# A change to a kernel

A Trainium2 kernel in raw Bass. Each change is traced through the code before it is run; then its result is given, and at the end why.

## The inputs

The reference program's inputs, by name, type and shape:

~~~text
x: float32 [4, 512, 512]
ctx_512: float32 [4, 512, 128]
L0_xattn_W0: float32 [8, 128, 64]
L0_xattn_a_self0: float32 [8, 64]
L0_xattn_a_neigh0: float32 [8, 64]
L0_xattn_b0: float32 [8, 64]
L0_xattn_W1: float32 [8, 512, 64]
L0_xattn_a_self1: float32 [8, 64]
L0_xattn_a_neigh1: float32 [8, 64]
L0_xattn_b1: float32 [8, 64]
L0_ffn_gate_w: float32 [64, 512]
L0_ffn_gate_up_proj: float32 [64, 512, 384]
L0_ffn_down_proj: float32 [64, 192, 512]
L0_ffn_shared_gate_w: float32 [384, 512]
L0_ffn_shared_up_w: float32 [384, 512]
L0_ffn_shared_down_w: float32 [512, 384]
~~~

## The kernel

This version passes the check below. Parts that the changes do not touch are left out, as marked.

~~~python
from contextlib import ExitStack
import concourse.bass as bass
import concourse.mybir as mybir
F32 = mybir.dt.float32
U32 = mybir.dt.uint32
I32 = mybir.dt.int32
ALU = mybir.AluOpType
ACT = mybir.ActivationFunctionType
AX_X = mybir.AxisListType.X
RMAX = bass.bass_isa.ReduceOp.max
P = 128
B, N, D = 4, 512, 512
FIN, H, O = 128, 8, 64
T = B * N
NT = T // P
TB = N // P
KC = D // P
E, TOPK, CAP = 64, 6, 128
I = 192
IH = I // 2
SI = 2 * I
SC = SI // P
ROW = D + E
# ... lines 24 to 28 left out
HALF = T // 2
# ... lines 30 to 38 left out
def allocate(nc, ctx, k):
    def sb(name, shape, dt=F32):
        return ctx.enter_context(nc.sbuf_tensor(name, shape, dt))
    k.x = sb("x", [P, NT, D])
    k.ident = sb("ident", [P, P])
    k.ones = sb("ones", [P, P])
    k.flag = sb("flag", [1, 1], I32)
# ... lines 46 to 51 stand in the diff
        def sb(name, shape, dt=F32):
            return ctx.enter_context(nc.sbuf_tensor(name, shape, dt))
        def sem(name):
            return ctx.enter_context(nc.semaphore(name))
        w0 = sb("w0", [P, H * O])
        w1 = sb("w1", [P, KC, H * O])
        absw = sb("absw", [P, KC + 1, H * O])
        b0t = sb("b0t", [P, KC])
        b1bc = sb("b1bc", [P, H * O])
        nodes = sb("nodes", [P, NT, FIN])
        small = sb("small", [H, 5, O])
        bounds = sb("bounds", [H, 8])
        bounds_max = sb("bounds_max", [H, 4])
# ... lines 65 to 68 left out
        top = sb("top", [P, NT, 8])
        top_ix = sb("top_ix", [P, NT, 8], U32)
        node = sb("node", [P, NT], U32)
        node2 = sb("node2", [P, NT], U32)
        bn = sb("bn", [P, NT, 6])
        mv = sb("mv", [P, NT, 2])
# ... lines 75 to 90 stand in the diff
        x_in = [sem(f"x_in{b}") for b in range(B)]
        nodes_in = [sem(f"nodes_in{b}") for b in range(B)]
        w_in, small_in, w1_in = sem("w_in"), sem("small_in"), sem("w1_in")
        consts = sem("consts")
        vch = sem("vch")
        node_ready, node2_in = sem("node_ready"), sem("node2_in")
        node_stored = [sem(f"node_stored{j}") for j in range(2)]
# ... lines 98 to 105 stand in the diff
        raw_in, wT_done, wT_sb = sem("raw_in"), sem("wT_done"), sem("wT_sb")
        bank = k.psum
        GT, L1, L2 = bank[0], bank[1:3], bank[3:5]
        CS = bank[5:7]
        WT = bank[1:3]
        wt = []
        for c in range(KC):
            wt.append(([gate_raw[:, :].rearrange("e (p c) -> e c p", c=KC)[:, c, :]], E, k.gateT[:, c, :]))
        for c in range(KC):
            for g in range(2):
                wt.append(([raw[:, g * SC + s, :].rearrange("q (p c) -> q c p", c=KC)[:, c, :] for s in range(SC)],
                           P, k.upT[:, c, g * SI:(g + 1) * SI]))
        for s in range(SC):
            wt.append(([raw_down[:, c, s * P:(s + 1) * P] for c in range(KC)], P, k.downT[:, s, :]))
        with nc.Block() as block:
            @block.sync
            def _(sp):
                def load_nodes(b):
                    sp.dma_start(nodes[:, b * TB:(b + 1) * TB, :],
                                 a["ctx"][b * N:(b + 1) * N, :].rearrange("(t p) f -> p t f", p=P)).then_inc(nodes_in[b], 16)
# ... lines 126 to 135 left out
                for c in range(KC):
                    sp.dma_start(w1[:, c, :].rearrange("f (h o) -> f h o", h=H),
                                 a["W1"][:, c * P:(c + 1) * P, :].rearrange("h f o -> f h o")).then_inc(w1_in, 16)
                sp.dma_start(b1bc[:], a["b1"].rearrange("h o -> (h o)").rearrange("(u d) -> u d", u=1)
                             .broadcast_to([P, H * O])).then_inc(w1_in, 16)
# ... lines 141 to 148 left out
                sp.dma_start(raw[:, 0:SC, :], a["sh_gate"].rearrange("(s p) d -> p s d", p=P)).then_inc(raw_in, 16)
                sp.dma_start(raw[:, SC:2 * SC, :], a["sh_up"].rearrange("(s p) d -> p s d", p=P)).then_inc(raw_in, 16)
                sp.dma_start(raw_down[:], a["sh_down"].rearrange("(c p) s -> p c s", p=P)).then_inc(raw_in, 16)
                for b in range(B):
                    sp.wait_ge(z2_ready, (b + 1) * TB)
                    sp.dma_start(a[f"feat_dram{b}"].rearrange("(t p) d -> p t d", p=P),
                                 feat[:, b % 2]).then_inc(feat_out[b % 2], 16)
            @block.gpsimd
            def _(pool):
                nc.gpsimd.memset(k.ident[:], 0.0).then_inc(pch, 1)
                pool.wait_ge(pch, 1)
# ... lines 160 to 166 stand in the diff
                                   node[:, b * TB:(b + 1) * TB], allow_slow_non_contiguous=True).then_inc(node_stored[b % 2], 16)
                def node_of_node(b):
                    pool.wait_ge(node_stored[b % 2], 16 * (b // 2 + 1))
# ... lines 170 to 173 left out
                store_node(0)
                for b in range(B):
                    if b + 1 < B:
# ... lines 177 to 183 stand in the diff
                    if b:
                        pool.wait_ge(x2_ready, b * TB)
# ... lines 186 to 189 left out
                    for t in range(TB):
                        n = b * TB + t
                        pool.wait_ge(picked_in[t], 16 * (b + 1))
                        nc.gpsimd.tensor_tensor(k.x[:, n, :], k.x[:, n, :], picked[:, t, :], ALU.add).then_inc(x2_ready, 1)
                    if b == 2:
                        pool.wait_ge(bounds_ready, 1)
                        nc.gpsimd.partition_all_reduce(bounds_max[:, 0:3], bounds[:, 0:3], H, RMAX).then_inc(reduced, 1)
# ... lines 197 to 199 left out
            def _(pe):
                def first_layer(b):
# ... lines 202 to 204 left out
                    for t in range(TB):
                        last = nc.tensor.transpose(GT[:, t * P:(t + 1) * P], nodes[:, b * TB + t, :], k.ident[:])
                    last.then_inc(gT_done, 1)
                    pe.wait_ge(gT_sb, b + 1)
# ... lines 209 to 215 stand in the diff
                    for t in range(TB):
                        n = b * TB + t
                        if n >= 2:
                            pe.wait_ge(s2_ready, n - 1)
                        for c in range(KC):
                            if t == 0:
                                pe.wait_ge(h1_ready, b * KC + c + 1)
                            last = nc.tensor.matmul(L2[t % 2][:], h1T[:, b % 2, c, t * P:(t + 1) * P], w1[:, c, :],
                                                    start=(c == 0), stop=(c == KC - 1))
                        last.then_inc(l2_done, 1)
                pe.wait_ge(consts, 1)
# ... lines 227 to 229 left out
                for b in range(B):
                    if b + 1 < B:
# ... lines 232 to 240 left out
                for j, (parts, r, dst) in enumerate(wt):
                    if j >= 2:
                        pe.wait_ge(wT_sb, j - 1)
                    for q, src in enumerate(parts):
                        last = nc.tensor.transpose(WT[j % 2][:, q * r:(q + 1) * r], src, k.ident[0:r, 0:r])
                    last.then_inc(wT_done, 1)
            @block.scalar
            def _(act):
                def first_layer(b):
                    act.wait_ge(gT_done, b + 1)
                    if b >= 2:
                        act.wait_ge(l1_done, (b - 1) * KC)
                    nc.scalar.activation(ctxT[:, b % 2, :], GT[:], ACT.Copy).then_inc(gT_sb, 1)
                    for c in range(KC):
# ... lines 255 to 262 stand in the diff
                for b in range(B):
                    if b + 1 < B:
                        first_layer(b + 1)
                    for t in range(TB):
# ... lines 267 to 274 stand in the diff
                            act.wait_ge(w1_in, 16 * (KC + 1))
                            nc.scalar.activation(absw[:, t, :], w1[:, t, :], ACT.Abs).then_inc(absw_done, 1)
# ... lines 277 to 282 left out
                    if b == 2:
                        act.wait_ge(gT_done, B)
# ... lines 285 to 289 left out
            def _(dve):
                chain = [0]
                def link(ins):
                    chain[0] += 1
                    ins.then_inc(vch, 1)
                    dve.wait_ge(vch, chain[0])
                def first_layer(b):
# ... lines 297 to 319 stand in the diff
                        last = nc.vector.max(top[:, t, :], k.x[:, t, :])
                    link(last)
                    for t in range(b * TB, (b + 1) * TB):
                        last = nc.vector.max_index(top_ix[:, t, :], top[:, t, :], k.x[:, t, :])
                    link(last)
                    nc.vector.tensor_copy(node[:, b * TB:(b + 1) * TB], top_ix[:, b * TB:(b + 1) * TB, 0]).then_inc(node_ready, 1)
                def second_layer(b, moments):
                    for t in range(TB):
                        n = b * TB + t
                        for j in moments[t]:
# ... lines 330 to 336 stand in the diff
                first_layer(0)
                largest(0)
# ... lines 339 to 345 left out
                dve.wait_ge(bn_ready, NT)
                for t in range(NT):
                    last = nc.vector.bn_aggr(mv[:, t, :], bn[:, t, :])
                link(last)
                nc.vector.tensor_scalar(rstd[:], mv[:, :, 1], EPS, None, ALU.add).then_inc(var_ready, 1)
# ... lines 351 to 353 left out
                nc.vector.tensor_tensor(bounds[:, 0:1], bounds[:, 3:4], bounds[:, 4:5], ALU.add)
                nc.vector.tensor_tensor(bounds[:, 1:2], bounds[:, 5:6], bounds[:, 6:7], ALU.add)
# ... lines 356 to 361 left out
                dve.wait_ge(rstd_ready, 1)
# ... lines 363 to 386 left out
def general_block(nc, k, a):
    with ExitStack() as ctx:
        def sb(name, shape, dt=F32):
            return ctx.enter_context(nc.sbuf_tensor(name, shape, dt))
# ... lines 391 to 397 left out
        rstd = sb("g_rstd", [P, TB])
        mhalf = sb("g_mhalf", [P, TB])
        mask = sb("g_mask", [P, TB, N])
        inT = sb("g_inT", [P, KC, N])
        feat = sb("g_feat", [P, TB, H * O])
# ... lines 403 to 413 left out
        bank = k.psum
# ... lines 415 to 428 left out
        def load_weights(sp):
            sp.dma_start(w0[:, 0, :].rearrange("f (h o) -> f h o", h=H), a["W0"].rearrange("h f o -> f h o")).then_inc(loaded, 16)
# ... lines 431 to 433 left out
            for j, name in enumerate(("a_self0", "a_neigh0", "b0", "a_self1", "a_neigh1", "b1")):
                sp.dma_start(avec[:, j, :], a[name].rearrange("h o -> (h o)").rearrange("(u d) -> u d", u=1)
                             .broadcast_to([P, H * O])).then_inc(loaded, 16)
# ... lines 437 to 485 left out
        with nc.Fori(0, B) as b:
            def load(sp):
                sp.dma_start(xg[:], a["x"][bass.ds(b, 1)].rearrange("u (t p) d -> p (u t) d", p=P)).then_inc(nodes_in, 16)
                sp.dma_start(cg[:], a["ctx"][bass.ds(b * N, N), :].rearrange("(t p) f -> p t f", p=P)).then_inc(nodes_in, 16)
# ... lines 490 to 492 left out
            stage(vector=each(lambda t: nc.vector.bn_stats(bn[:, t, :], xg[:, t, :])),
                  tensor=each(lambda t: nc.tensor.transpose(bank[0][:, t * P:(t + 1) * P], cg[:, t, :], k.ident[:])))
            stage(vector=each(lambda t: nc.vector.bn_aggr(mv[:, t, :], bn[:, t, :])),
                  scalar=lambda: nc.scalar.activation(inT[:, 0, :], bank[0][:], ACT.Copy))
            stage(vector=lambda: nc.vector.tensor_scalar(rstd[:], mv[:, :, 1], EPS, None, ALU.add))
            stage(gpsimd=lambda: nc.gpsimd.tensor_tensor(rstd[:], rstd[:], mhalf[:], ALU.pow))
            stage(vector=each(lambda t: nc.vector.tensor_scalar(work[:, t, :], xg[:, t, :], mv[:, t, 0:1], rstd[:, t:t + 1],
                                                                ALU.subtract, ALU.mult)))
            stage(vector=lambda: nc.vector.tensor_scalar(flat(mask[:]), flat(work[:]), -1.0, 1.0, ALU.mult, ALU.add))
            stage(vector=lambda: nc.vector.tensor_scalar(flat(mask[:]), flat(mask[:]), MASK_VAL, None, ALU.mult))
            layer(1, w0, 0)
            stage(tensor=each(lambda q: nc.tensor.transpose(bank[q // TB][:, (q % TB) * P:(q % TB + 1) * P],
                                                            o[:, q % TB, (q // TB) * P:(q // TB + 1) * P], k.ident[:]), KC * TB))
            stage(scalar=each(lambda c: nc.scalar.activation(inT[:, c, :], bank[c][:], ACT.Copy), KC))
            layer(KC, w1, 3)
            stage(vector=lambda: nc.vector.tensor_tensor(k.x[:, bass.ds(b * TB, TB), :], xg[:], o[:], ALU.add))
def experts_block(nc, k, a):
    with ExitStack() as ctx:
        def sb(name, shape, dt=F32):
            return ctx.enter_context(nc.sbuf_tensor(name, shape, dt))
        def sem(name):
            return ctx.enter_context(nc.semaphore(name))
        bank = k.psum
        gateT, upT, downT = k.gateT, k.upT, k.downT
# ... lines 517 to 523 stand in the diff
        nmax = sb("nmax", [P, TB])
        lg = sb("lg", [P, TB, E])
        ex = sb("ex", [P, TB, E])
        esum = sb("esum", [P, TB])
        rsum = sb("rsum", [P, TB])
        key = sb("key", [P, TB, E])
        ktop = sb("ktop", [P, TB, 8])
# ... lines 531 to 549 stand in the diff
        gxT = sb("gxT", [P, 2, KC, P])
        slot_w = sb("slot_w", [P, 2, 1])
# ... lines 552 to 554 left out
        y = sb("y", [P, 2, D])
        idx_g = sb("idx_g", [P, U, 1], U32)
# ... lines 557 to 563 stand in the diff
        logits, nmax_ready, exp_done, rows_full, left_ready, leftT_done, val_ready = (
            sem(s) for s in ("logits", "nmax_ready", "exp_done", "rows_full", "left_ready", "leftT_done", "val_ready"))
        cand_ready, both_in, slots_ready, slotsT_done, table_ready = (
            sem(s) for s in ("cand_ready", "both_in", "slots_ready", "slotsT_done", "table_ready"))
        sup_done, sg_ready, shid_ready, sdn_done, x3_ready, x3_out = (
            sem(s) for s in ("sup_done", "sg_ready", "shid_ready", "sdn_done", "x3_ready", "x3_out"))
        w_in = [sem(f"ew_in{u}") for u in range(U)]
        g_in = [sem(f"eg_in{u}") for u in range(U)]
# ... lines 572 to 578 stand in the diff
                    w = a[name]
                    return w[e] if isinstance(e, int) else w[bass.ds(e, 1)].rearrange("u r n -> (u r) n")
# ... lines 581 to 583 left out
            def _(sp):
                for u in range(U):
                    load_expert(sp, u, u)
                for b in range(B):
                    sp.wait_ge(rows_full, b + 1)
                    sp.dma_start(a["rows_dram"][b * N:(b + 1) * N, :].rearrange("(t p) r -> p t r", p=P),
                                 rows[:, b % 2]).then_inc(rows_out[b % 2], 16)
                sp.wait_ge(cand_ready, 1)
                sp.dma_start(both[:, 0:CAP], cand[0:E, :]).then_inc(both_in, 16)
                sp.dma_start(both[:, CAP:2 * CAP], cand[E:2 * E, :]).then_inc(both_in, 16)
                for b in range(B):
                    sp.wait_ge(x3_ready, (b + 1) * TB)
                    sp.dma_start(a["out"][b * N:(b + 1) * N, :].rearrange("(t p) d -> p t d", p=P),
                                 k.x[:, b * TB:(b + 1) * TB, :]).then_inc(x3_out, 16)
                with sp.Fori(1, E // U) as i:
                    for u in range(U):
                        sp.wait_ge(dn_done, (i - 1) * U + u + 1)
# ... lines 601 to 618 stand in the diff
                            pool.wait_ge(scat, e * 16)
                        pool.sem_inc(pool_passed, 1)
                    nc.gpsimd.tensor_copy(idx_s[:, u % 2, :], table[:, bass.ds(e, 1)]).then_inc(y_free, 1)
# ... lines 622 to 624 left out
                    pool.indirect_dma_start(a["out"][:, :], bass.IndirectOffsetOnAxis(ap=idx_s[:, u % 2, :], axis=0),
                                            y[:, u % 2, :], None, compute_op=ALU.add).then_inc(scat, 16)
                pool.wait_ge(table_ready, 1)
                for j in range(2):
                    pool.wait_ge(rows_out[j], 16 * B // 2)
                for e in range(U - 1):
                    nc.gpsimd.tensor_copy(idx_g[:, e, :], table[:, e:e + 1]).then_inc(pidx, 1)
# ... lines 632 to 634 left out
                def gather_ahead(n, i, u):
# ... lines 636 to 642 left out
                    nc.gpsimd.tensor_copy(idx_g[:, s, :], table[:, bass.ds(e, 1)]).then_inc(pidx, 1)
# ... lines 644 to 653 left out
                pool.wait_ge(x3_out, 16 * B)
                for i in turns(pool, E // U - 1):
                    turn(i, False)
                turn(E // U - 1, True)
                pool.wait_ge(scat, 16 * E)
            @block.tensor
            def _(pe):
                def gate(b):
                    for t in range(TB):
                        n = b * TB + t
                        pe.wait_ge(xn_ready, n + 1)
                        if n >= 2:
                            pe.wait_ge(xT_sb, n - 1)
                        for c in range(KC):
# ... lines 668 to 689 stand in the diff
                    for t in range(TB):
                        n = b * TB + t
                        if n >= 2:
                            pe.wait_ge(x3_ready, n - 1)
# ... lines 694 to 723 stand in the diff
                    for c in range(KC):
                        last = nc.tensor.transpose(GT[u % 2][:, c * P:(c + 1) * P], gx[:, u % U, c * P:(c + 1) * P], k.ident[:])
# ... lines 726 to 750 left out
                pe.wait_ge(table_ready, 1)
                pe.wait_ge(x3_ready, NT)
# ... lines 753 to 755 left out
                with pe.Fori(1, E // U - 1) as i:
                    for u in range(U):
                        step(i, u, False, False)
                for u in range(U):
                    step(E // U - 1, u, False, u == U - 1)
                down(E - 1, U - 1)
            @block.scalar
            def _(act):
                def transposed(b):
                    for t in range(TB):
                        n = b * TB + t
                        act.wait_ge(xT_done, n + 1)
                        nc.scalar.activation(xnT[:, :, n * P:(n + 1) * P], XT[t % 2][:].rearrange("p (c q) -> p c q", c=KC),
                                             ACT.Copy).then_inc(xT_sb, 1)
                def gate_exp(b):
                    act.wait_ge(nmax_ready, b + 1)
                    if b:
                        act.wait_ge(rows_full, b)
                    for t in range(TB):
# ... lines 775 to 798 stand in the diff
                                         ACT.Copy).then_inc(gxT_ready, 1)
                def step(i, u, last_step):
# ... lines 801 to 804 left out
                    nc.scalar.activation(eg[:], bank[4 + u % 2][:, 0:I], ACT.Silu).then_inc(eg_ready, 1)
# ... lines 806 to 808 left out
                for i in turns(act, E // U - 1):
                    for u in range(U):
                        step(i, u, False)
                for u in range(U):
# ... lines 813 to 819 stand in the diff
                    ins.then_inc(vch, 1)
                    dve.wait_ge(vch, chain[0])
                def moments(b):
                    for t in range(TB):
                        last = nc.vector.bn_stats(bn[:, b % 2, t, :], k.x[:, b * TB + t, :])
                    link(last)
                    for t in range(TB):
                        last = nc.vector.bn_aggr(mv[:, b % 2, t, :], bn[:, b % 2, t, :])
                    link(last)
                    nc.vector.tensor_scalar(rstd[:, b % 2], mv[:, b % 2, :, 1], EPS, None, ALU.add).then_inc(var_ready, 1)
                def norm(b):
                    dve.wait_ge(rstd_ready, b + 1)
                    if b >= 2:
                        dve.wait_ge(rows_out[b % 2], 16)
                        dve.wait_ge(xT_done, (b - 1) * TB)
                    for t in range(TB):
                        nc.vector.tensor_scalar(
                            rows[:, b % 2, t, 0:D].rearrange("q (c p) -> q c p", c=KC),
                            k.x[:, b * TB + t, :].rearrange("q (p c) -> q c p", c=KC),
                            mv[:, b % 2, t, 0:1], rstd[:, b % 2, t:t + 1], ALU.subtract, ALU.mult).then_inc(xn_ready, 1)
                def route(b):
# ... lines 841 to 847 stand in the diff
                    link(last)
                    nc.vector.tensor_scalar(nmax[:], top[:, :, 0], -1.0, None, ALU.mult).then_inc(nmax_ready, 1)
                    for t in range(TB):
                        last = nc.vector.tensor_scalar(key[:, t, :], lg[:, t, :], top[:, t, 0:1], EXP_FLOOR,
                                                       ALU.subtract, ALU.max)
                    link(last)
                    for t in range(TB):
                        last = nc.vector.max(ktop[:, t, :], key[:, t, :])
                    link(last)
                    for t in range(TB):
                        nc.vector.match_replace(krep[:, t, :], ktop[:, t, :], key[:, t, :], -1000.0)
                        last = nc.vector.max_index(kix[:, t, :], ktop[:, t, :], key[:, t, :])
                    link(last)
                    nc.vector.tensor_copy(kixf[:], kix[:])
                    link(nc.vector.tensor_scalar(krep[:], krep[:], -500.0, None, ALU.is_gt))
                    for j in (TOPK, TOPK + 1):
                        for t in range(TB):
                            last = nc.vector.scalar_tensor_tensor(krep[:, t, :], iota_e[:], kixf[:, t, j:j + 1],
                                                                  krep[:, t, :], ALU.is_equal, ALU.add)
                        link(last)
                    nc.vector.tensor_copy(left[:, b * TB * E:(b + 1) * TB * E],
                                          krep[:].rearrange("p t e -> p (t e)")).then_inc(left_ready, 1)
                    dve.wait_ge(exp_done, b + 1)
                    nc.vector.reciprocal(rsum[:], esum[:])
                    link(nc.vector.scalar_tensor_tensor(ex[:], krep[:], 0.0, ex[:], ALU.is_equal, ALU.mult))
                    for t in range(TB):
                        last = nc.vector.tensor_scalar(rows[:, b % 2, t, D:ROW], ex[:, t, :], rsum[:, t:t + 1], None, ALU.mult)
# ... lines 875 to 885 stand in the diff
                    nc.vector.tensor_tensor(k.x[:, n, :], SD[t % 2][:], k.x[:, n, :], ALU.add).then_inc(x3_ready, 1)
                def extract(r):
                    link(nc.vector.max(cand[:, r * 8:(r + 1) * 8], val[:]))
                    last = nc.vector.match_replace(val[:], cand[:, r * 8:(r + 1) * 8], val[:], 0.0)
                    if r == R - 1:
                        last.then_inc(cand_ready, 1)
                    else:
                        link(last)
                def merge(r):
                    link(nc.vector.max(slots[:, r * 8:(r + 1) * 8], both[:]))
                    if r < R - 1:
                        link(nc.vector.match_replace(both[:], slots[:, r * 8:(r + 1) * 8], both[:], 0.0))
                R = CAP // 8
                moments(0)
                moments(1)
                norm(0)
                norm(1)
                route(0)
# ... lines 904 to 954 stand in the diff
                    nc.vector.tensor_scalar(y[:, u % 2, :], bank[6][:], slot_w[:, u % 2, :], None, ALU.mult).then_inc(y_ready, 1)
                def step(i, u, first):
# ... lines 957 to 965 left out
                    nc.vector.tensor_tensor(hid[:].rearrange("s j p -> s p j"), bank[4 + u % 2][:, I:2 * I].rearrange("s (p j) -> s p j", j=2),
                                            eg[:].rearrange("s (p j) -> s p j", j=2), ALU.mult).then_inc(hid_ready, 1)
# ... lines 968 to 970 left out
                    nc.vector.tensor_copy(hidT[:, u % 2, :, :].rearrange("p j q -> p (j q)"), bank[3][0:IH, 0:2 * P]).then_inc(hidT_ready, 1)
                for u in range(U):
                    step(0, u, u == 0)
                with dve.Fori(1, E // U) as i:
# ... lines 975 to 1012 left out
~~~

## The check

Each version is built for the chip and then run in the instruction-level simulator with its race detector on. The run must end, and the outputs must be finite and agree with the reference within bounds. A version can fail by a data race, a semaphore race, a deadlock, NaN or inf, wrong values, a read of memory that it has not written, or a refusal by the build. The simulator fills memory that was never written with NaN and refuses most reads of bytes that still belong to an earlier tile.

## Change 1, to the kernel above

~~~diff
--- before.py
+++ after.py
@@ -46,6 +46,9 @@
     k.gateT = sb("gateT", [P, KC, E])
     k.upT = sb("upT", [P, KC, 2 * SI])
     k.downT = sb("downT", [P, SC, D])
+    k.mhalf = sb("mhalf", [P, NT])
+    k.iota_e = sb("iota_e", [P, E])
+    k.order = sb("order", [P, HALF])
     k.psum = [ctx.enter_context(nc.psum_tensor(f"bank{i}", [P, 512], F32)) for i in range(8)]
 def attention_block(nc, k, a):
     with ExitStack() as ctx:
@@ -75,16 +78,17 @@
         rstd = sb("rstd", [P, NT])
         gap = sb("gap", [P, NT])
         lead = sb("lead", [P, NT])
-        mhalf = sb("mhalf", [P, NT])
         ctxT = sb("ctxT", [P, 2, N])
         h1T = sb("h1T", [P, 2, KC, N])
         ex1 = sb("ex1", [P, 2, N])
-        em1 = sb("em1", [P, 2, N])
+        re1 = sb("re1", [P, 2, N])
         s2 = sb("s2", [P, 2, H * O])
         ex2 = sb("ex2", [P, 2, H * O])
-        em2 = sb("em2", [P, 2, H * O])
+        re2 = sb("re2", [P, 2, H * O])
         feat = sb("feat", [P, 2, TB, H * O])
         picked = sb("picked", [P, TB, H * O])
+        iota_ei = sb("iota_ei", [P, E], I32)
+        order_i = sb("order_i", [P, HALF], I32)
         gate_raw = sb("gate_raw", [E, D])
         raw = sb("raw", [P, 2 * SC, D])
         raw_down = sb("raw_down", [P, KC, SI])
@@ -98,8 +102,8 @@
         feat_out = [sem(f"feat_out{j}") for j in range(2)]
         picked_in = [sem(f"picked_in{t}") for t in range(TB)]
         gT_done, gT_sb = sem("gT_done"), sem("gT_sb")
-        l1_done, l1_exp, l1_em, h1_ready = (sem(s) for s in ("l1_done", "l1_exp", "l1_em", "h1_ready"))
-        l2_done, s2_ready, l2_exp, em2_ready, z2_ready, x2_ready = (sem(s) for s in ("l2_done", "s2_ready", "l2_exp", "em2_ready", "z2_ready", "x2_ready"))
+        l1_done, l1_exp, h1_ready = (sem(s) for s in ("l1_done", "l1_exp", "h1_ready"))
+        l2_done, s2_ready, l2_exp, z2_ready, x2_ready = (sem(s) for s in ("l2_done", "s2_ready", "l2_exp", "z2_ready", "x2_ready"))
         absw_done, colsum_done, abs_small, bounds_ready, reduced, rstd_ready, var_ready, rows_ready = (
             sem(s) for s in ("absw_done", "colsum_done", "abs_small", "bounds_ready", "reduced", "rstd_ready", "var_ready", "rows_ready"))
         pch, bn_ready = sem("pch"), sem("bn_ready")
@@ -160,7 +164,15 @@
                 nc.gpsimd.affine_select(out=k.ident[:], in_=k.ident[:], compare_op=ALU.not_equal, fill=1.0,
                                         base=0, pattern=[[-1, P]], channel_multiplier=1)
                 nc.gpsimd.memset(k.ones[:], 1.0)
-                nc.gpsimd.memset(mhalf[:], -0.5).then_inc(consts, 1)
+                nc.gpsimd.memset(k.mhalf[:], -0.5).then_inc(consts, 1)
+                nc.gpsimd.iota(iota_ei[:], pattern=[[1, E]], base=0, channel_multiplier=0).then_inc(pch, 1)
+                for u in range(2):
+                    pool.wait_ge(pch, u + 2)
+                    nc.gpsimd.iota(order_i[u * E:(u + 1) * E, :], pattern=[[-2 * P, NT // 2], [-1, P]],
+                                   base=3 * T - u * P, channel_multiplier=0).then_inc(pch, 1)
+                pool.wait_ge(pch, 4)
+                nc.gpsimd.tensor_copy(k.iota_e[:], iota_ei[:])
+                nc.gpsimd.tensor_copy(k.order[:], order_i[:])
                 def store_node(b):
                     pool.wait_ge(node_ready, b + 1)
                     pool.dma_start(a[f"node_dram{b}"].rearrange("(t p) u -> p (t u)", p=P),
@@ -177,7 +189,7 @@
                         store_node(b + 1)
                     node_of_node(b)
                 pool.wait_ge(var_ready, 1)
-                nc.gpsimd.tensor_tensor(rstd[:], rstd[:], mhalf[:], ALU.pow).then_inc(rstd_ready, 1)
+                nc.gpsimd.tensor_tensor(rstd[:], rstd[:], k.mhalf[:], ALU.pow).then_inc(rstd_ready, 1)
                 pool.wait_ge(node2_in, 16 * NT)
                 for b in range(B):
                     pool.wait_ge(feat_out[b % 2], 16 * (b // 2 + 1))
@@ -209,7 +221,7 @@
                     for c in range(KC):
                         m = b * KC + c
                         if m >= 2:
-                            pe.wait_ge(h1_ready, m - 1)
+                            pe.wait_ge(l1_exp, m - 1)
                         nc.tensor.matmul(L1[c % 2][:], w0[:, c * P:(c + 1) * P], ctxT[:, b % 2, :],
                                          start=True, stop=True).then_inc(l1_done, 1)
                 def second_layer(b):
@@ -255,8 +267,9 @@
                         m = b * KC + c
                         act.wait_ge(l1_done, m + 1)
                         if m >= 2:
-                            act.wait_ge(l1_em, m - 1)
-                        nc.scalar.activation(ex1[:, c % 2, :], L1[c % 2][:], ACT.Exp,
+                            act.wait_ge(h1_ready, m - 1)
+                        nc.scalar.activation(ex1[:, c % 2, :], L1[c % 2][:], ACT.Exp, bias=b0t[:, c:c + 1])
+                        nc.scalar.activation(re1[:, c % 2, :], L1[c % 2][:], ACT.Relu,
                                              bias=b0t[:, c:c + 1]).then_inc(l1_exp, 1)
                 act.wait_ge(w_in, 32)
                 first_layer(0)
@@ -267,8 +280,9 @@
                         n = b * TB + t
                         act.wait_ge(s2_ready, n + 1)
                         if n >= 2:
-                            act.wait_ge(em2_ready, n - 1)
-                        nc.scalar.activation(ex2[:, t % 2, :], s2[:, t % 2, :], ACT.Exp).then_inc(l2_exp, 1)
+                            act.wait_ge(z2_ready, n - 1)
+                        nc.scalar.activation(ex2[:, t % 2, :], s2[:, t % 2, :], ACT.Exp)
+                        nc.scalar.activation(re2[:, t % 2, :], s2[:, t % 2, :], ACT.Relu).then_inc(l2_exp, 1)
                         if b == 0 and t == 0:
                             nc.scalar.activation(absw[:, KC, :], w0[:], ACT.Abs).then_inc(absw_done, 1)
                         if b == 0:
@@ -297,23 +311,17 @@
                     for c in range(KC):
                         m = b * KC + c
                         dve.wait_ge(l1_exp, m + 1)
-                        if m >= 2:
-                            dve.wait_ge(h1_ready, m - 1)
-                        nc.vector.tensor_scalar(em1[:, c % 2, :], ex1[:, c % 2, :], 1.0, -1.0,
-                                                ALU.min, ALU.add).then_inc(l1_em, 1)
-                        dve.wait_ge(l1_em, m + 1)
                         if b >= 2 and c == 0:
                             dve.wait_ge(l2_done, (b - 1) * TB)
-                        nc.vector.scalar_tensor_tensor(h1T[:, b % 2, c, :], L1[c % 2][:], b0t[:, c:c + 1],
-                                                       em1[:, c % 2, :], ALU.add, ALU.max).then_inc(h1_ready, 1)
+                        nc.vector.scalar_tensor_tensor(h1T[:, b % 2, c, :], ex1[:, c % 2, :], -1.0,
+                                                       re1[:, c % 2, :], ALU.add, ALU.min).then_inc(h1_ready, 1)
                 def elu2(n):
                     b, t, s = n // TB, n % TB, n % 2
                     dve.wait_ge(l2_exp, n + 1)
-                    nc.vector.tensor_scalar(em2[:, s, :], ex2[:, s, :], 1.0, -1.0, ALU.min, ALU.add).then_inc(em2_ready, 1)
-                    dve.wait_ge(em2_ready, n + 1)
                     if b >= 2 and t == 0:
                         dve.wait_ge(feat_out[b % 2], 16)
-                    nc.vector.tensor_tensor(feat[:, b % 2, t, :], s2[:, s, :], em2[:, s, :], ALU.max).then_inc(z2_ready, 1)
+                    nc.vector.scalar_tensor_tensor(feat[:, b % 2, t, :], ex2[:, s, :], -1.0, re2[:, s, :],
+                                                   ALU.add, ALU.min).then_inc(z2_ready, 1)
                 def largest(b):
                     dve.wait_ge(x_in[b], 16)
                     for t in range(b * TB, (b + 1) * TB):
@@ -330,7 +338,7 @@
                             nc.vector.bn_stats(bn[:, j, :], k.x[:, j, :]).then_inc(bn_ready, 1)
                         dve.wait_ge(l2_done, n + 1)
                         if n >= 2:
-                            dve.wait_ge(z2_ready, n - 1)
+                            dve.wait_ge(l2_exp, n - 1)
                         nc.vector.tensor_tensor(s2[:, t % 2, :], L2[t % 2][:], b1bc[:], ALU.add).then_inc(s2_ready, 1)
                         if n:
                             elu2(n - 1)
@@ -517,7 +525,6 @@
         bn = sb("bn_c", [P, 2, TB, 6])
         mv = sb("mv_c", [P, 2, TB, 2])
         rstd = sb("rstd_c", [P, 2, TB])
-        mhalf = sb("mhalf_c", [P, TB])
         rows = sb("rows", [P, 2, TB, ROW])
         xnT = sb("xnT", [P, KC, T])
         top = sb("top_c", [P, TB, 8])
@@ -531,19 +538,16 @@
         kix = sb("kix", [P, TB, 8], U32)
         kixf = sb("kixf", [P, TB, 8])
         krep = sb("krep", [P, TB, E])
-        iota_e = sb("iota_e", [P, E])
-        iota_ei = sb("iota_ei", [P, E], I32)
+        iota_e, order = k.iota_e, k.order
         left = sb("left", [P, NT * E])
-        order_i = sb("order_i", [P, HALF], I32)
-        order = sb("order", [P, HALF])
         val = sb("val", [P, HALF])
         cand = sb("cand", [P, CAP])
         both = sb("both", [E, 2 * CAP])
         slots = sb("slots", [E, CAP])
         late = sb("late", [E, CAP])
         table = sb("table", [P, E], U32)
-        sg = sb("sg", [P, N])
-        shid = sb("shid", [P, SC, N])
+        sg = sb("sg", [P, 2, N])
+        shid = sb("shid", [P, 2, SC, N])
         gu_w = sb("gu_w", [P, U, KC, 2 * I])
         dn_w = sb("dn_w", [IH, U, 2, D])
         gx = sb("gx", [P, U, ROW])
@@ -557,7 +561,7 @@
         idx_s = sb("idx_s", [P, 2, 1], U32)
         lg_ready = sem("lg_ready")
         rows_out = [sem(f"rows_out{j}") for j in range(2)]
-        cc, vch = sem("cc"), sem("vch_c")
+        vch = sem("vch_c")
         pool_passed = sem("pool_passed")
         var_ready, rstd_ready, xn_ready, xT_done, xT_sb = (
             sem(s) for s in ("var_ready_c", "rstd_ready_c", "xn_ready", "xT_done", "xT_sb"))
@@ -572,7 +576,8 @@
         pidx, gT_done, gxT_ready, w_copied, gu_done, eg_ready, hid_ready, hT_done, hidT_ready, dn_done, y_ready, y_free, scat = (
             sem(s) for s in ("pidx", "egT_done", "gxT_ready", "w_copied", "gu_done", "eg_ready", "hid_ready",
                              "hT_done", "hidT_ready", "dn_done", "y_ready", "y_free", "scat"))
-        XT, LG, UP, SD = bank[0:2], bank[2:4], bank[4:6], bank[6:8]
+        XT, LG, UP, SD = bank[0:2], bank[2], bank[3:7], bank[0:2]
+        LEFT = (bank[2], bank[7])
         with nc.Block() as block:
             def load_expert(sp, e, u):
                 def of(name):
@@ -601,18 +606,9 @@
                         load_expert(sp, i * U + u, u)
             @block.gpsimd
             def _(pool):
-                nc.gpsimd.memset(mhalf[:], -0.5)
-                nc.gpsimd.iota(iota_ei[:], pattern=[[1, E]], base=0, channel_multiplier=0).then_inc(cc, 1)
-                for u in range(2):
-                    pool.wait_ge(cc, u + 1)
-                    nc.gpsimd.iota(order_i[u * E:(u + 1) * E, :], pattern=[[-2 * P, NT // 2], [-1, P]],
-                                   base=3 * T - u * P, channel_multiplier=0).then_inc(cc, 1)
-                pool.wait_ge(cc, 3)
-                nc.gpsimd.tensor_copy(iota_e[:], iota_ei[:])
-                nc.gpsimd.tensor_copy(order[:], order_i[:]).then_inc(cc, 1)
                 for b in range(B):
                     pool.wait_ge(var_ready, b + 1)
-                    nc.gpsimd.tensor_tensor(rstd[:, b % 2], rstd[:, b % 2], mhalf[:], ALU.pow).then_inc(rstd_ready, 1)
+                    nc.gpsimd.tensor_tensor(rstd[:, b % 2], rstd[:, b % 2], k.mhalf[:, 0:TB], ALU.pow).then_inc(rstd_ready, 1)
                 def scatter(e, u):
                     if not (isinstance(e, int) and e == 0):
                         if due(e * 16):
@@ -668,22 +664,23 @@
                             last = nc.tensor.transpose(XT[t % 2][:, c * P:(c + 1) * P], rows[:, b % 2, t, c * P:(c + 1) * P],
                                                        k.ident[:])
                         last.then_inc(xT_done, 1)
-                    if b >= 2:
-                        pe.wait_ge(lg_ready, b - 1)
+                    if b:
+                        pe.wait_ge(lg_ready, b)
                     for t in range(TB):
                         n = b * TB + t
                         pe.wait_ge(xT_sb, n + 1)
                         for c in range(KC):
-                            last = nc.tensor.matmul(LG[b % 2][:, t * E:(t + 1) * E], xnT[:, c, n * P:(n + 1) * P],
+                            last = nc.tensor.matmul(LG[:, t * E:(t + 1) * E], xnT[:, c, n * P:(n + 1) * P],
                                                     gateT[:, c, :], start=(c == 0), stop=(c == KC - 1))
                     last.then_inc(logits, 1)
                 def shared_up(b, s):
-                    if b + s:
-                        pe.wait_ge(sg_ready, b * SC + s)
-                        pe.wait_ge(shid_ready, b * SC + s)
+                    m = b * SC + s
+                    if m >= 2:
+                        pe.wait_ge(sg_ready, m - 1)
+                        pe.wait_ge(shid_ready, m - 1)
                     for g in range(2):
                         for c in range(KC):
-                            last = nc.tensor.matmul(UP[g][:], upT[:, c, g * SI + s * P:g * SI + (s + 1) * P],
+                            last = nc.tensor.matmul(UP[2 * (m % 2) + g][:], upT[:, c, g * SI + s * P:g * SI + (s + 1) * P],
                                                     xnT[:, c, b * N:(b + 1) * N], start=(c == 0), stop=(c == KC - 1))
                         last.then_inc(sup_done, 1)
                 def shared_down(b):
@@ -694,30 +691,37 @@
                         for s in range(SC):
                             if t == 0:
                                 pe.wait_ge(shid_ready, b * SC + s + 1)
-                            last = nc.tensor.matmul(SD[t % 2][:], shid[:, s, t * P:(t + 1) * P], downT[:, s, :],
+                            last = nc.tensor.matmul(SD[t % 2][:], shid[:, b % 2, s, t * P:(t + 1) * P], downT[:, s, :],
                                                     start=(s == 0), stop=(s == SC - 1))
                         last.then_inc(sdn_done, 1)
-                def shared(b):
-                    for s in range(SC):
-                        shared_up(b, s)
-                        if b == 2 and s == 0:
-                            pe.wait_ge(left_ready, B)
-                            for j in range(NT // 2):
-                                last = nc.tensor.transpose(bank[j // 4][:, (j % 4) * P:(j % 4 + 1) * P],
-                                                           left[:, j * 2 * E:(j + 1) * 2 * E], k.ident[:])
-                                if j % 4 == 3:
-                                    last.then_inc(leftT_done, 1)
-                    shared_down(b)
                 gate(0)
-                shared(0)
                 gate(1)
+                shared_up(0, 0)
+                shared_up(0, 1)
                 gate(2)
-                shared(1)
+                shared_up(0, 2)
                 gate(3)
-                shared(2)
-                shared(3)
+                shared_up(1, 0)
+                pe.wait_ge(xT_sb, NT)
+                shared_down(0)
+                shared_up(1, 1)
+                pe.wait_ge(left_ready, B)
+                for j in range(NT // 2):
+                    last = nc.tensor.transpose(LEFT[j // 4][:, (j % 4) * P:(j % 4 + 1) * P],
+                                               left[:, j * 2 * E:(j + 1) * 2 * E], k.ident[:])
+                    if j % 4 == 3:
+                        last.then_inc(leftT_done, 1)
+                shared_up(1, 2)
+                shared_down(1)
+                for s in range(SC):
+                    shared_up(2, s)
+                shared_down(2)
+                shared_up(3, 0)
                 pe.wait_ge(slots_ready, 1)
-                nc.tensor.transpose(bank[2][:, 0:E], slots[:], k.ident[0:E, 0:E]).then_inc(slotsT_done, 1)
+                nc.tensor.transpose(bank[7][:, 0:E], slots[:], k.ident[0:E, 0:E]).then_inc(slotsT_done, 1)
+                shared_up(3, 1)
+                shared_up(3, 2)
+                shared_down(3)
                 GT, GU, HT, DN = bank[0:2], bank[4:6], bank[3], bank[6]
                 def transposes(n, u, i1):
                     pe.wait_ge(g_in[u % U], 16 * i1)
@@ -775,24 +779,29 @@
                         last = nc.scalar.activation(ex[:, t, :], lg[:, t, :], ACT.Exp, bias=nmax[:, t:t + 1],
                                                     accum_out=esum[:, t:t + 1])
                     last.then_inc(exp_done, 1)
-                def silu(b):
-                    for s in range(SC):
-                        act.wait_ge(sup_done, b * (2 * SC) + 2 * s + 1)
-                        if b + s:
-                            act.wait_ge(shid_ready, b * SC + s)
-                        nc.scalar.activation(sg[:], UP[0][:], ACT.Silu).then_inc(sg_ready, 1)
+                def silu(b, s):
+                    m = b * SC + s
+                    act.wait_ge(sup_done, 2 * m + 1)
+                    if m >= 2:
+                        act.wait_ge(shid_ready, m - 1)
+                    nc.scalar.activation(sg[:, m % 2, :], UP[2 * (m % 2)][:], ACT.Silu).then_inc(sg_ready, 1)
                 transposed(0)
+                transposed(1)
                 gate_exp(0)
-                silu(0)
-                transposed(1)
+                silu(0, 0)
+                silu(0, 1)
                 transposed(2)
                 gate_exp(1)
+                silu(0, 2)
+                transposed(3)
                 gate_exp(2)
-                silu(1)
-                transposed(3)
+                silu(1, 0)
                 gate_exp(3)
-                silu(2)
-                silu(3)
+                silu(1, 1)
+                silu(1, 2)
+                for b in (2, 3):
+                    for s in range(SC):
+                        silu(b, s)
                 def gx_copy(n, u):
                     act.wait_ge(gT_done, n + 1)
                     nc.scalar.activation(gxT[:, u % 2, :, :].rearrange("p c q -> p (c q)"), bank[u % 2][:],
@@ -813,7 +822,6 @@
                     step(E // U - 1, u, u == U - 1)
             @block.vector
             def _(dve):
-                dve.wait_ge(cc, 4)
                 chain = [0]
                 def link(ins):
                     chain[0] += 1
@@ -841,7 +849,7 @@
                     dve.wait_ge(logits, b + 1)
                     if b:
                         dve.wait_ge(exp_done, b)
-                    nc.vector.tensor_copy(lg[:].rearrange("p t e -> p (t e)"), LG[b % 2][:, 0:TB * E]).then_inc(lg_ready, 1)
+                    nc.vector.tensor_copy(lg[:].rearrange("p t e -> p (t e)"), LG[:, 0:TB * E]).then_inc(lg_ready, 1)
                     dve.wait_ge(lg_ready, b + 1)
                     for t in range(TB):
                         last = nc.vector.max(top[:, t, :], lg[:, t, :])
@@ -875,11 +883,12 @@
                     last.then_inc(rows_full, 1)
                     dve.wait_ge(rows_full, b + 1)
                 def shared_up(b, s):
-                    dve.wait_ge(sup_done, b * (2 * SC) + 2 * s + 2)
-                    dve.wait_ge(sg_ready, b * SC + s + 1)
-                    if s == 0 and b:
-                        dve.wait_ge(sdn_done, b * TB)
-                    nc.vector.tensor_tensor(shid[:, s, :], UP[1][:], sg[:], ALU.mult).then_inc(shid_ready, 1)
+                    m = b * SC + s
+                    dve.wait_ge(sup_done, 2 * m + 2)
+                    dve.wait_ge(sg_ready, m + 1)
+                    if s == 0 and b >= 2:
+                        dve.wait_ge(sdn_done, (b - 1) * TB)
+                    nc.vector.tensor_tensor(shid[:, b % 2, s, :], UP[2 * (m % 2) + 1][:], sg[:, m % 2, :], ALU.mult).then_inc(shid_ready, 1)
                 def shared_down(b, t):
                     n = b * TB + t
                     dve.wait_ge(sdn_done, n + 1)
@@ -904,51 +913,50 @@
                 moments(2)
                 shared_up(0, 0)
                 norm(2)
+                route(1)
                 moments(3)
                 shared_up(0, 1)
+                norm(3)
                 shared_up(0, 2)
+                route(2)
+                shared_up(1, 0)
+                route(3)
                 for t in range(TB):
                     shared_down(0, t)
-                route(1)
-                norm(3)
-                route(2)
-                for s in range(SC):
-                    shared_up(1, s)
-                for t in range(TB):
-                    shared_down(1, t)
-                route(3)
-                shared_up(2, 0)
+                shared_up(1, 1)
                 for q in range(2):
                     dve.wait_ge(leftT_done, q + 1)
-                    link(nc.vector.scalar_tensor_tensor(val[:, q * 512:(q + 1) * 512], bank[q][:], -2.0 * T,
+                    link(nc.vector.scalar_tensor_tensor(val[:, q * 512:(q + 1) * 512], LEFT[q][:], -2.0 * T,
                                                         order[:, q * 512:(q + 1) * 512], ALU.mult, ALU.add))
                 rounds = iter(range(R))
                 for _ in range(2):
                     extract(next(rounds))
-                shared_up(2, 1)
-                for _ in range(2):
-                    extract(next(rounds))
-                shared_up(2, 2)
+                shared_up(1, 2)
                 for t in range(TB):
                     extract(next(rounds))
-                    shared_down(2, t)
+                    shared_down(1, t)
                 for s in range(2):
                     for _ in range(3):
                         extract(next(rounds))
-                    shared_up(3, s)
+                    shared_up(2, s)
                 for r in rounds:
                     extract(r)
-                shared_up(3, 2)
+                shared_up(2, 2)
                 dve.wait_ge(both_in, 32)
-                for r in range(0, R):
-                    merge(r)
-                    if r % 4 == 3:
-                        shared_down(3, r // 4)
+                for t in range(TB):
+                    for r in range(4 * t, 4 * t + 4):
+                        merge(r)
+                    shared_down(2, t)
                 link(nc.vector.tensor_scalar(late[:], slots[:], float(T) + 0.5, 2.0 * T, ALU.is_gt, ALU.mult))
                 link(nc.vector.scalar_tensor_tensor(late[:], late[:], float(T), slots[:], ALU.add, ALU.subtract))
                 nc.vector.tensor_copy(slots[:], late[:]).then_inc(slots_ready, 1)
+                shared_up(3, 0)
                 dve.wait_ge(slotsT_done, 1)
-                nc.vector.tensor_copy(table[:], bank[2][:, 0:E]).then_inc(table_ready, 1)
+                nc.vector.tensor_copy(table[:], bank[7][:, 0:E]).then_inc(table_ready, 1)
+                shared_up(3, 1)
+                shared_up(3, 2)
+                for t in range(TB):
+                    shared_down(3, t)
                 def scaled(n, u):
                     dve.wait_ge(dn_done, n + 1)
                     dve.wait_ge(y_free, n + 1)
~~~

### Trace

1. The diff in order:
   - Persistent `k.mhalf`, `k.iota_e`, `k.order` are added.
   - In attention, `em1`/`em2` become `re1`/`re2`, temporaries `iota_ei`/`order_i` are added, and semaphores `l1_em`/`em2_ready` go.
   - The pool gains iotas on `pch` and two copies.
   - PE waits `l1_exp` for L1 banks. ACT adds Relu and waits `h1_ready`/`z2_ready`. DVE fuses both ELUs, and its `s2` wait becomes `l2_exp`.
   - In experts, `cc` and the constants go, and `sg`/`shid` get two slots.
   - Banks: XT 0-1, LG 2, UP 3-6, SD 0-1, LEFT 2 and 7, slots transpose 7.
   - PE, ACT and DVE orders are rewritten.

2. ELU arithmetic. The new form is `min(exp(x) - 1, relu(x))`. For x = 2 it is min(6.39, 2) = 2; for x = -1 it is min(-0.632, 0) = -0.632. An exp that overflows gives min(inf, x) = x, and the old code also stored the raw exponential. Near zero the difference is rounding only. The values agree.

3. L1 and ex1 slots. ACT at m issues Exp, then Relu with `.then_inc(l1_exp, 1)`. Does the increment cover Exp? The Trainium skill's PSUM page calls the ScalarE queue strict FIFO, and the increment fires on completion of the later instruction. PE at m=2 waits `l1_exp` 1, so both reads of bank L1[0] are over; DVE no longer reads L1. ACT at m=2 waits `h1_ready` 1, so DVE has read `ex1[0]` and `re1[0]`. At m=15 the waits are 14, which is m=13, the same slot. Both reuse directions are covered.

4. Could `h1_ready` instead of `l1_em` block ACT? At m=10 it needs 9, so DVE must do m=8, which waits `l2_done` 4. PE issues `second_layer(0)` before `first_layer(2)`, so the value 4 arrives. No cycle there.

5. s2, ex2, re2. DVE at n=2 waits `l2_exp` 1, so ACT has read `s2[0]`; the fused op no longer reads `s2`. ACT at n=2 waits `z2_ready` 1, given by `elu2(0)` in DVE's n=1 trip. At n=15 ACT waits 14, given by `elu2(13)` in trip 14. DVE at n=15 waits `l2_exp` 14, and ACT trip 13 needs only `z2_ready` 12. The feat wait `feat_out[b % 2]` stays. Closed.

6. Pool constants. `pch`: first memset gives 1, `iota_ei` gives 2, u=0 waits 2 and gives 3, u=1 waits 3 and gives 4, and the copies wait 4. `order_i[64:128]` starts at a legal partition, and values up to 6144 are exact in fp32. The copies have no increment, and `dve.wait_ge(cc, 4)` is gone. Who orders them before DVE's first `iota_e` read? They are ahead of attention's pool work, including `rstd_ready` and the `x2_ready` adds, and the reader is in a later `nc.Block()`. `gateT`, `upT` and `downT` cross the same boundary with no experts-side wait of their own, as does `k.x`. In the printed code the block boundary orders these. `consts` still follows `k.mhalf`, whose experts reader is the pool itself. Left-out lines might use `pch`; none printed does.

7. Space. Experts grow by 2 KiB for `sg` and 6 KiB for `shid`, less the 4 KiB `order_i` and small pieces. Attention gains about 8.5 KiB. U is left out; with U=4 the experts and persistent tensors come near 199 KiB of about 208, so growth of about 4 KiB fits, though the total cannot be formed exactly.

8. Gate banks. `gate(b)` waits `lg_ready` b before writing bank 2: b=1 waits 1, b=3 waits 3. For b=1 the wait stands after the transposes, so ACT's `transposed(1)` before `gate_exp(0)` can finish. Route 0 supplies `lg_ready` 1. XT slots keep `xT_sb` n-1.

9. SD shares banks 0-1 with XT. At `shared_down(0)` trips n=0 and n=1 have no `x3_ready` wait. The line `pe.wait_ge(xT_sb, NT)` demands all 16 ACT reads first, and no XT write follows. LEFT[0] is bank 2: `left_ready` 4 comes after route 3's `lg` copy on DVE. LEFT[1] is bank 7, first use here. The slots transpose into bank 7 waits `slots_ready`, after DVE's `LEFT[1]` read. No conflict remains.

10. UP slots. m=0 uses banks 3,4; m=1 banks 5,6; m=2 waits `sg_ready` 1 and `shid_ready` 1; m=11 waits 10 and 10. ACT waits `sup_done` 2m+1 and DVE 2m+2: at m=11 these are 23 and 24, the total being 24. `sg[m % 2]` is guarded by `shid_ready` m-1. `shid[b % 2]` at b=2 waits `sdn_done` 4, at b=3 waits 8, the ends of downs 0 and 1. All match.

11. Does the reordered start deadlock? DVE: norm 0, norm 1, route 0. PE gives logits 1; ACT exp 0; route 0 ends. DVE up(0,0) uses PE's m=0, issued before gate 2. DVE norm 2 gives `xn_ready` 12, so gate 2 transposes. Route 1 needs `exp_done` 2: ACT passes silu(0,1) (`sup_done` 3), then `transposed(2)`, then exp 1. DVE up(0,1) and norm 3 follow; norm 3 needs `rows_out[1]` 16 from `rows_full` 2, already given. Up(0,2): PE m=2 needs shid 1. Route 2 needs `transposed(3)`, fed by gate 3 after norm 3. Up(1,0) precedes route 3 on DVE and silu(1,0) precedes `gate_exp(3)` on ACT; PE m=3 needs shid 2. It moves.

12. The later part. Down 0 needs shid 3, present. PE m=4 needs shid 3; LEFT follows; m=5 needs shid 4, DVE's up(1,1), issued before the `leftT_done` wait. Extract rounds: 2 + 4 + 6 + 4 = 16, so `cand_ready` arrives and SP supplies `both_in` 32. Merge runs 4 × 4 = 16. PE m=9 needs shid 8. PE then waits `slots_ready`, which DVE sends before its up(3,0). m=11 needs shid 10, from up(3,0). Down 3 ends with `x3_ready` 16.

13. Reuse by experts. PE waits `table_ready` and `x3_ready` NT; the latter follows all reads of banks 0, 1 and 3-6, the former the read of bank 7. Route's single `lg`, `ex` and `nmax` keep the `exp_done` b and `rows_full` b waits. Rows slots at norm 2 and norm 3 keep `xT_done` 4 and 8. These close.

14. Weighing. No fault follows from the printed lines. The riskiest new access is SD's write into banks 0-1, closed by `pe.wait_ge(xT_sb, NT)`; next is the cross-block read of `k.order`, ordered by the block boundary. Residual risk lies in left-out lines and near-tie rounding. The forecast is a pass.

Verdict before the run: it passes the check (chance of passing: 87 in 100).

### Result

The version passed the check.

## Why change 1 passed

A near version failed with a data race:

~~~text
RaceCondition: Single-core race (core 0)
READ(mhalf_c) without proper synchronization with prior op WRITE(mhalf_c) which is Pool instruction #72, but this READ is only synchronized with Pool instructions through #71.
Prior Instruction I-2459 :  PL Memset out=[dt.float32@mhalf_c_set:[[4, 128], [1, 4]]] mode=Const constant=3204448256 
Current Instruction I-2461 :  PL TensorTensor wait:S[var_ready_c]>=1 out=[dt.float32@rstd_c_set:[[8, 128], [1, 4]]] in=[dt.float32@rstd_c_set:[[8, 128], [1, 4]], dt.float32@mhalf_c_set:[[4, 128], [1, 4]]] op=AluOpType.pow  update:S[rstd_ready_c]++1
~~~

From that version to this one:

~~~diff
--- before.py
+++ after.py
@@ -47,4 +47,5 @@
     k.upT = sb("upT", [P, KC, 2 * SI])
     k.downT = sb("downT", [P, SC, D])
+    k.mhalf = sb("mhalf", [P, NT])
     k.iota_e = sb("iota_e", [P, E])
     k.order = sb("order", [P, HALF])
@@ -78,5 +79,4 @@
         gap = sb("gap", [P, NT])
         lead = sb("lead", [P, NT])
-        mhalf = sb("mhalf", [P, NT])
         ctxT = sb("ctxT", [P, 2, N])
         h1T = sb("h1T", [P, 2, KC, N])
@@ -165,5 +165,5 @@
                                         base=0, pattern=[[-1, P]], channel_multiplier=1)
                 nc.gpsimd.memset(k.ones[:], 1.0)
-                nc.gpsimd.memset(mhalf[:], -0.5).then_inc(consts, 1)
+                nc.gpsimd.memset(k.mhalf[:], -0.5).then_inc(consts, 1)
                 nc.gpsimd.iota(iota_ei[:], pattern=[[1, E]], base=0, channel_multiplier=0).then_inc(pch, 1)
                 for u in range(2):
@@ -190,5 +190,5 @@
                     node_of_node(b)
                 pool.wait_ge(var_ready, 1)
-                nc.gpsimd.tensor_tensor(rstd[:], rstd[:], mhalf[:], ALU.pow).then_inc(rstd_ready, 1)
+                nc.gpsimd.tensor_tensor(rstd[:], rstd[:], k.mhalf[:], ALU.pow).then_inc(rstd_ready, 1)
                 pool.wait_ge(node2_in, 16 * NT)
                 for b in range(B):
@@ -526,5 +526,4 @@
         mv = sb("mv_c", [P, 2, TB, 2])
         rstd = sb("rstd_c", [P, 2, TB])
-        mhalf = sb("mhalf_c", [P, TB])
         rows = sb("rows", [P, 2, TB, ROW])
         xnT = sb("xnT", [P, KC, T])
@@ -608,8 +607,7 @@
             @block.gpsimd
             def _(pool):
-                nc.gpsimd.memset(mhalf[:], -0.5)
                 for b in range(B):
                     pool.wait_ge(var_ready, b + 1)
-                    nc.gpsimd.tensor_tensor(rstd[:, b % 2], rstd[:, b % 2], mhalf[:], ALU.pow).then_inc(rstd_ready, 1)
+                    nc.gpsimd.tensor_tensor(rstd[:, b % 2], rstd[:, b % 2], k.mhalf[:, 0:TB], ALU.pow).then_inc(rstd_ready, 1)
                 def scatter(e, u):
                     if not (isinstance(e, int) and e == 0):
~~~

The easiest place to break was the Pool's own use of the -0.5 tile. In the passing kernel, `nc.gpsimd.memset(mhalf[:], -0.5)` carried no increment. It was followed by iotas that incremented `cc` and by Pool waits up to `pool.wait_ge(cc, 3)`, which likely covered the memset.

The near version had moved those iotas away and kept the bare memset. The only wait left before the `pow` was `pool.wait_ge(var_ready, b + 1)`, which DVE meets. The message names the pair: Memset I-2459, Pool instruction #72, and TensorTensor I-2461, synchronized "only" through #71. The rule comes from the message: program order on Pool does not order a read after a write; a wait or an explicit drain must cover the writer's completion.

This version deletes that memset. `nc.gpsimd.memset(k.mhalf[:], -0.5).then_inc(consts, 1)` runs in attention. The next iota increments `pch`, and `pool.wait_ge(pch, u + 2)` then waits for it. The experts read, `k.mhalf[:, 0:TB]`, comes in a later `nc.Block()`. No run separates what the `pch` wait and the block boundary each contribute.

On a chip. No chip run of this version is shown, and a pass in the simulator leaves that open.

The trace in hindsight. The forecast was right. Step 6 decided it, but only partly. It follows `pch` and the block boundary, yet passes `k.mhalf` with "whose experts reader is the pool itself". A reader that is also on Pool orders nothing, as the near version's message shows. The trace never asks what had covered the deleted Pool memset, and step 14 ranks the SD banks as the riskiest place instead.

Step 12 is false in "m=5 needs shid 4, DVE's up(1,1)": `shid_ready` 4 comes from m=3, which is up(1,0); up(1,1) is m=4 and gives 5. The order still moves.

Step 4's PE issue order rests on left-out lines, and step 7's 199 KiB rests on a guessed U. The pass settles the doubt about space, and the one about `k.order` across blocks for the checker only.

To carry over. When instructions that increment and are waited on are moved out of a Pool block, check each remaining bare Pool write whose reader is also on Pool: a wait or an explicit drain must still cover that write's completion before the read.
